# A change to a kernel

A Trainium2 kernel in raw Bass. Each change is traced through the code before it is run; then its result is given, and at the end why.

## The inputs

From the reference program:

~~~python
kernel_name = 'mk_macaron_d1_jaxref_r4_67c260'
~~~

The reference program's inputs, by name, type and shape:

~~~text
L0_attn_x: float32 [8, 1024, 256]
L0_attn_ln_g: float32 [256]
L0_attn_ln_b: float32 [256]
L0_attn_h1_w1: float32 [256, 1024]
L0_attn_h1_b1: float32 [1024]
L0_attn_h1_w2: float32 [1024, 256]
L0_attn_h1_b2: float32 [256]
L0_attn_h2_w1: float32 [256, 1024]
L0_attn_h2_b1: float32 [1024]
L0_attn_h2_w2: float32 [1024, 256]
L0_attn_h2_b2: float32 [256]
L0_attn_fm_w1: float32 [256, 1024]
L0_attn_fm_b1: float32 [1024]
L0_attn_fm_w2: float32 [1024, 256]
L0_attn_fm_b2: float32 [256]
L0_ffn_rms_w: float32 [256]
L0_ffn_gate_w: float32 [64, 256]
L0_ffn_w13: float32 [64, 256, 256]
L0_ffn_w2: float32 [64, 128, 256]
L0_ffn_sw_gate: float32 [256, 128]
L0_ffn_sw_up: float32 [256, 128]
L0_ffn_sw_down: float32 [128, 256]
~~~

## The kernel

This version passes the check below. Parts that the changes do not touch are left out, as marked.

~~~python
from contextlib import ExitStack
import concourse.bass as bass
import numpy as np
from concourse import mybir
fp32 = mybir.dt.float32
bf16 = mybir.dt.bfloat16
u32 = mybir.dt.uint32
ALU = mybir.AluOpType
ACT = mybir.ActivationFunctionType
AX = mybir.AxisListType
ds = bass.ds
P = 128
D = 256
KD = D // P
# ... lines 15 to 18 left out
GROUPS = TILES // GT
GW = GT * P
# ... lines 21 to 44 left out
def keep_turning(pe, out, zeros, times):
    for _ in range(times):
        pe.matmul(out, zeros[:, 0:P], zeros[:, :], start=True, stop=True)
def rows(ap, g, tiles=GT):
    v = ap.rearrange("(g t p) n -> g p t n", t=tiles, p=P)
    return v[ds(g, 1), :, :, :].rearrange("a p t n -> p (a t) n")
class Semaphores:
# ... lines 52 to 54 left out
    def take(self, gathers, late):
        if late:
            handle = self.spent.pop()
            self.late.append(handle)
            self.taken.append(handle)
# ... lines 60 to 68 left out
        self.taken.append(handle)
# ... lines 70 to 83 left out
class Kit:
    def __init__(self, nc, ctx, outer, tag):
        self.nc, self.ctx, self.outer, self.tag = nc, ctx, outer, tag
    def sb(self, name, shape, dt=fp32):
        return self.ctx.enter_context(self.nc.sbuf_tensor(f"{self.tag}_{name}", shape, dt))
    def ps(self, name, shape, dt=fp32):
        return self.ctx.enter_context(self.nc.psum_tensor(f"{self.tag}_{name}", shape, dt))
    def sem(self, name, gathers=False, late=False):
        return self.outer.take(gathers, late)
class Early:
    N, GATHERED = 4, 2
    def __init__(self, nc, kit, w):
        self.w, at = w, nc.sbuf_top - 5 * 4096
        def tiles(name, shape):
            nonlocal at
            out = []
            for s in range(self.N):
                out.append(nc.alloc_sbuf_tensor_at(f"early_{name}{s}", shape, fp32, offset=at))
                at += 4 * int(np.prod(shape[1:]))
            return out
        self.xg, self.w13, self.w2 = tiles("xg", [P, CH, D]), tiles("w13", [P, KD, 2 * INNER]), tiles("w2", [P, D])
# ... lines 105 to 110 left out
def dispatch(nc, outer, tag, consts, routing, x, w, xn_d, base_d, home, early):
    RX, RN, RB, F = 6, 4, 5, 2
    with ExitStack() as ctx:
        kit = Kit(nc, ctx, outer, tag)
        sb, ps, sem = kit.sb, kit.ps, kit.sem
# ... lines 116 to 122 left out
        xn_t = [sb(f"xn_t{s}", [P, KD, GW]) for s in range(F)]
        silu = [sb(f"silu{s}", [P, GW]) for s in range(F)]
        hidden = [sb(f"hidden{s}", [P, GW]) for s in range(F)]
# ... lines 126 to 134 left out
        before = [sb(f"before{s}", [P, GT, EXPERTS], bf16) for s in range(F)]
# ... lines 136 to 143 left out
        ps_t = [ps(f"ps_t{k}", [P, GW]) for k in range(KD)]
        ps_logits = ps_t[0][:, 0:GT * EXPERTS].rearrange("p (t e) -> p t e", t=GT)
        ps_place = ps("ps_place", [P, GT, EXPERTS])
        ps_gate, ps_up = ps("ps_gate", [P, GW]), ps("ps_up", [P, GW])
# ... lines 148 to 168 left out
        def _(sp):
# ... lines 170 to 205 left out
        def _(pool):
# ... lines 207 to 224 left out
            def counts(g):
                now, masks = before[g % F], either[g % F]
# ... lines 227 to 234 left out
                pool.tensor_tensor(before[(g + 1) % F][:, 0, :], now[:, GT - 1, :], masks[:, GT - 1, :], ALU.add).then_inc(carried, 1)
            pool.memset(before[0][:, 0, :], 0.0).then_inc(carried, 1)
# ... lines 237 to 263 left out
        def _(act):
# ... lines 265 to 277 left out
            def copy_turned(g):
# ... lines 279 to 281 left out
                for k in range(KD):
                    last = act.activation(xn_t[g % F][:, k, :], ps_t[k][:, :], ACT.Copy)
# ... lines 284 to 289 left out
            def tokens(g):
# ... lines 291 to 294 left out
                act.activation(token_of[s][:, :, :, 0, :], chosen[s][:, :, :, :], ACT.Copy, scale=consts["partition"][:, 0:1]).then_inc(token_ready, 1)
                for t in range(GT):
                    last = act.activation(token_of[s][:, :, t, 1, :], chosen[s][:, :, t, :], ACT.Copy, scale=float(g * GT + t))
# ... lines 298 to 300 left out
            act.activation(gate[:, :, :], ps_t[0][:, 0:KD * EXPERTS].rearrange("p (k e) -> p k e", k=KD), ACT.Copy).then_inc(gate_ready, 1)
# ... lines 302 to 314 left out
        def _(dve):
# ... lines 316 to 423 left out
        def _(pe):
            zeros = consts["zeros"]
            def turn(g):
                pe.wait_ge(weighed, g + 1)
                if g:
                    pe.wait_ge(index_done, GT * g)
                for k in range(KD):
                    for t in range(GT):
                        last = pe.transpose(ps_t[k][:, t * P:(t + 1) * P], xn[g % RN][:, t, k * P:(k + 1) * P], consts["eye"][:, :])
                last.then_inc(turned, 1)
# ... lines 434 to 454 left out
            def places(g):
# ... lines 456 to 459 left out
                for t in range(GT):
                    pe.matmul(ps_place[:, t, :], consts["earlier"][:, :], either[g % F][:, t, :], start=True, stop=False)
                    last = pe.matmul(ps_place[:, t, :], consts["ones"][:, :], before[g % F][:, t, :], start=False, stop=True)
# ... lines 463 to 479 left out
            turn(0)
            pe.wait_ge(sw_loaded, 16 * 3)
            for g in range(GROUPS):
                router(g)
                gate_up(g)
                if g + 1 < GROUPS:
                    turn(g + 1)
# ... lines 487 to 495 left out
def experts(nc, outer, tag, consts, routing, w, xn_d, y_d, home, early):
    R, F, X = 4, 2, 3
    fr = mybir.dt.float32r
    with ExitStack() as ctx:
        kit = Kit(nc, ctx, outer, tag)
        sb, ps, sem = kit.sb, kit.ps, kit.sem
        w13, w2, xg = early.w13, early.w2, early.xg
        w13_hi, w13_lo = [[sb(f"w13_{part}{s}", [P, KD, 2 * INNER], fr) for s in range(F)] for part in ("hi", "lo")]
        x_hi, x_lo = [[sb(f"x_{part}{s}", [P, KD, CAP], fr) for s in range(X)] for part in ("hi", "lo")]
# ... lines 505 to 523 left out
        def _(sp):
# ... lines 525 to 550 left out
        def _(pool):
# ... lines 552 to 561 left out
        def _(act):
            def round_weights(e):
# ... lines 564 to 569 left out
                act.activation(w13_hi[e % F][:, :, :], w13[e % R][:, :, :], ACT.Copy).then_inc(w_rounded, 1)
            def round_rows(e):
# ... lines 572 to 574 left out
                act.activation(x_hi[e % X][:, :, :], ps_t[e % F][:, :, :], ACT.Copy).then_inc(x_rounded, 1)
# ... lines 576 to 580 left out
            def copy_y(e):
# ... lines 582 to 584 left out
                act.activation(y[e % R][:, :, :], ps_y[e % F][:, :, :], ACT.Copy).then_inc(y_copied, 1)
# ... lines 586 to 607 left out
        def _(dve):
# ... lines 609 to 641 left out
        def _(pe):
            def turn(e):
                pe.wait_ge(rows_loaded[e % R], 2 * 16 * (e // R + 1))
                if e >= F:
                    pe.wait_ge(x_split, e - F + 1)
                for k in range(KD):
                    for c in range(CH):
                        last = pe.transpose(ps_t[e % F][:, k, c * P:(c + 1) * P], xg[e % R][:, c, k::KD], consts["eye"][:, :])
                last.then_inc(turned, 1)
# ... lines 651 to 674 left out
            turn(0)
            turn(1)
            gate_up(0)
            turn(2)
            for e in range(EXPERTS):
                if e + 3 < EXPERTS:
                    turn(e + 3)
# ... lines 682 to 684 left out
class Home:
# ... lines 686 to 688 left out
        sb, sem = self.kit.sb, self.kit.sem
# ... lines 690 to 696 left out
    def load(self, sp):
# ... lines 698 to 702 left out
        for s, name in enumerate(("h1", "h2", "fm")):
            sp.dma_start(self.b1[:, s, :], w[name + "_b1"].rearrange("(c p) -> p c", p=P), allow_slow_non_contiguous=True).then_inc(self.b_loaded, 16)
        for s, name in enumerate(("h1", "h2")):
# ... lines 706 to 709 left out
    def make_weights(self):
        fr = mybir.dt.float32r
        self.weights_at = -(-self.kit.nc.sbuf_base // 32) * 32
        self.w1 = [[self.kit.sb(f"w1_{m}_{part}", [P, KD, 1024], fr) for part in "hl"] for m in range(3)]
        self.w2 = [[self.kit.sb(f"w2_{m}_{part}", [P, 1024 // P, D], fr) for part in "hl"] for m in range(3)]
    def part(self, n, p):
        return (self.w1, self.w2)[n % 2][n // 2][p][:, :, :].rearrange("p a b -> p (a b)")
    def round(self, act, n):
        act.wait_ge(self.loaded[n], 16)
        act.activation(self.part(n, 0), self.room[:, n, :], ACT.Copy).then_inc(self.rounded, 1)
# ... lines 720 to 722 left out
def attention_to_end(nc, outer, tag, consts, routing, home, w, base_d, y_d, base1_d, xs_d, meta_d, y2_d, out):
    fr = mybir.dt.float32r
    FC = 1024 // P
    RING, GELUS, PARTS, LAG = 3, 2, 3, 2
    H1, H2, FM = range(3)
    PER = 3 * FC
    HALVES = GROUPS
    XR = 4
    CB = GT // 2
    CW = CB * P
    def item(j, pos):
        return pos if j == 0 else PER * j - FC + pos
# ... lines 735 to 741 stand in the diff
            uses[bank, j, what] = used[bank]
            used[bank] += 1
    for j in range(HALVES + 2):
        if j >= 2:
            if j != HALVES:
                take_work(j, TURN_X)
                take_work(j, LOGITS, (0,))
        if j <= HALVES:
            take_work(j, TURN_M)
        if j == HALVES:
            take_work(j, TURN_X)
            take_work(j, LOGITS, (0,))
        if j >= 2:
            take_work(j, PLACES, (0,))
        if j == 0:
            take_work(j, TURN_N)
# ... lines 758 to 769 stand in the diff
        w1, w2, b1, b2 = home.w1, home.w2, home.b1, home.b2
        g_row, b_row, b2_row = home.g_row, home.b_row, home.b2_row
# ... lines 772 to 781 stand in the diff
        state = [sb(f"state{s}", [P, KD, D]) for s in range(2)]
        zn = room[:, 0:4096].rearrange("p (j a t d) -> p j a t d", j=2, a=2, t=GT)
        x1 = room[:, 6144:10240].rearrange("p (j t d) -> p j t d", j=XR, t=GT)
        ye = room[:, 10240:12288].rearrange("p (t k d) -> p t k d", t=GT, k=2)
        t_rows = sb("t_rows", [P, GT, D])
        table_in = sb("table_in", [P, 1])
        x_bn, u_bn, p_bn = [sb(f"{c}_bn", [P, GT, 6]) for c in "xup"]
        x_mv, u_mv, p_mv = [sb(f"{c}_mv", [P, GT, 2]) for c in "xup"]
        u_eps, u_r1, p_eps, p_r1 = [sb(f"small{k}", [P, GT]) for k in range(4)]
# ... lines 791 to 796 left out
        xn_t = w2_rows[:, :, :].rearrange("p t d -> p (t d)").rearrange("p (k n) -> p k n", k=KD)
        place_in = scores[:, :, :].rearrange("p c n -> p (c n)")[:, 0:2 * GT * EXPERTS].rearrange("p (k t e) -> p k t e", k=2, t=GT)
# ... lines 799 to 804 left out
        before, carry = sb("before", [P, GT - 1, EXPERTS], bf16), [sb(f"carry{s}", [P, EXPERTS], bf16) for s in range(2)]
# ... lines 806 to 808 left out
        ring = [ps(f"ring{s}", [P, GW]) for s in range(RING)]
        acc = [ps(f"acc{s}", [P, GW]) for s in range(3)]
        work = [ps(f"work{s}", [P, GW]) for s in range(2)]
        def split_up(flat, first, count, size, form, **sizes):
            return [flat[:, first + s * size:first + (s + 1) * size].rearrange(form, **sizes) for s in range(count)]
# ... lines 814 to 822 left out
        e_silu, e_hidden = [[flat(tile, "p k d -> p (k d)")[:, s * CAP:(s + 1) * CAP] for s in range(EF)] for tile in state]
        xn_last = t_rows[:, :, :]
        who = gelu[0][:, 0:EXPERTS * CH].bitcast(u32).rearrange("p (e c) -> p e c", c=CH)
        ps_t = [ring[s][:, :].rearrange("p (k n) -> p k n", k=KD) for s in range(EF)]
        ps_gu = [bank[:, :].rearrange("p (a n) -> p a n", a=2) for bank in (ring[2], acc[0])]
        ps_y = [bank[:, :].rearrange("p (c d) -> p c d", c=CH) for bank in (acc[1], acc[2])]
        at = [home.weights_at]
        def over(name, shape):
            size = 4 * int(np.prod(shape[1:]))
            at[0] += size
            assert at[0] <= home.weights_at + 6 * 16384
            return nc.alloc_sbuf_tensor_at(f"final_{name}", shape, fp32, offset=at[0] - size)
        FR, FY, FF, FE, FS = 13, 4, 2, 4, 4
# ... lines 836 to 838 left out
        f_scale, f_shift, f_work, f_odds = [over(name, [P, TILES]) for name in ("scale", "shift", "work", "odds")]
        total += [over("total6", [P, GT, D]), over("total7", [P, GT, D]), xn, t_rows]
        total = [tile[:, :, :] for tile in total + [w2_rows] + over_hid]
# ... lines 842 to 845 left out
        xf_t = [over(f"xf_t{s}", [P, KD, GW]) for s in range(FF)]
        f_silu, f_hidden = [[over(f"{name}{s}", [P, GW]) for s in range(FF)] for name in ("silu", "hidden")]
        f_gate, f_up = [ring[0], ring[2]], [ring[1], acc[0]]
        f_down = [bank[:, :].rearrange("p (t d) -> p t d", t=2) for bank in (acc[1], acc[2])]
# ... lines 850 to 856 left out
        def f_turned_in(g):
            return acc[1:3] if g == 1 else work
        def over_by(g):
            if g < FE:
                return max(0, g - FF + 1)
            return FE if g < FE + FF else g - FF + 1
        def xn_of(h):
            return xn[:, :, :] if h < HALVES - 1 else xn_last
        def x1_of(j):
# ... lines 866 to 877 stand in the diff
        x_stored = [sem(f"x_stored{s}") for s in range(XR)]
        fills, xs_zeroed, y2_zeroed, meta_filled = sem("fills"), sem("xs_zeroed"), sem("y2_zeroed"), sem("meta_filled")
        o_stats, o_ready, o_rooted, o_scaled = sem("o_stats"), sem("o_ready"), sem("o_rooted"), sem("o_scaled")
        x_ready = sem("x_ready")
        normed, based, weighed, x_turned = sem("normed"), sem("based"), sem("weighed"), sem("x_turned")
        max_done, index_done, gap_done, expert_done = sem("max_done"), sem("index_done"), sem("gap_done"), sem("expert_done")
        chosen_done, either_ready, counted = sem("chosen_done"), sem("either_ready"), sem("counted")
        place_in_done, place_ready, slot_step, slots_ready = sem("place_in_done"), sem("place_ready"), sem("slot_step"), sem("slots_ready")
        xs_scattered, meta_scattered = [[sem(f"{name}{s}", gathers=True) for s in range(2)] for name in ("xs_scattered", "meta_scattered")]
# ... lines 887 to 904 left out
        work_full = [sem(f"work_full{s}") for s in range(2)]
        scores_out, masked, w2_ready, state_ready, t_gelu = sem("scores_out"), sem("masked"), sem("w2_ready"), sem("state_ready"), sem("t_gelu")
        def slots_landed(e):
            s = e % YR
            base_halves = HALVES // XR if s >= YR - XR else 0
            return slots_loaded[s], 16 * (base_halves + e // YR + 1)
        def total_landed(g):
            if g < 10:
                return total_loaded[g], 16
            return (x_stored[g - 10], 16 * ((HALVES - 2 - (g - 10) - 1) // XR + 2)) if g < FR else (total_loaded[g - FR], 16 * 2)
        def scattered(sems, h):
# ... lines 916 to 924 stand in the diff
            FILLS = 16
            SPAN = SLOTS // FILLS // P
            def load_base(j):
                if j >= XR:
                    sp.wait_ge(x_stored[j % XR], 16 * (j // XR))
                sp.dma_start(x1_of(j), rows(base_d, j)).then_inc(base_loaded[j % XR], 16)
            def store(j):
                sp.wait_ge(based, GT * (j + 1))
                sp.dma_start(rows(base1_d, j), x1_of(j)).then_inc(x_stored[j % XR], 16)
            def fill_zeros(dst, n, done):
                out = dst.rearrange("(n p r) (a d) -> n p (r a) d", n=FILLS, p=P, d=D // 2)
# ... lines 936 to 1037 left out
        def _(pool):
# ... lines 1039 to 1070 left out
            def counts(h):
                pool.wait_ge(either_ready, h + 1)
                pool.wait_ge(counted, 4 * h)
                for t in range(GT):
                    dst = before[:, t, :] if t < GT - 1 else carry[(h + 1) % 2][:, :]
                    src = before[:, t - 1, :] if t else carry[h % 2][:, :]
                    if t:
                        pool.wait_ge(counted, 4 * h + t)
                    pool.tensor_tensor(dst, src, either[:, t, :], ALU.add).then_inc(counted, 1)
# ... lines 1080 to 1103 left out
                xs, zs = x1_of(j), z_of(j)
                pool.wait_ge(n_ready, 8 * (j + 1))
                pool.wait_ge(z_ready, GT * (j + 1))
                for t in range(GT):
                    pool.tensor_tensor(xs[:, t, :], xs[:, t, :], zs[:, t, :], ALU.add).then_inc(sums_done, 1)
                pool.wait_ge(sums_done, 12 * j + 4)
                for t in range(GT):
                    pool.tensor_tensor(zs[:, t, :], zs[:, t, :], b_row[:, :], ALU.add).then_inc(sums_done, 1)
                for t in range(GT):
                    pool.tensor_tensor(xs[:, t, :], xs[:, t, :], b2_row[:, :], ALU.add).then_inc(sums_done, 1)
# ... lines 1114 to 1120 stand in the diff
            gather(0)
            pool.iota(spare_id, pattern=[[1, SLOTS // P]], base=2 * TOKENS, channel_multiplier=SLOTS // P).then_inc(fills, 1)
            pool.wait_ge(fills, 1)
            pool.iota(lane[:, :, :], pattern=[[TOKENS, 2], [P, GT]], base=0, channel_multiplier=1,
                      allow_small_or_imprecise_dtypes=True).then_inc(fills, 1)
            pool.memset(carry[0][:, :], 0.0).then_inc(fills, 1)
            first_roots()
            gather(1)
            sums(0)
# ... lines 1130 to 1184 left out
        def _(act):
            act.activation(table_in[:, :], consts["partition"][:, :], ACT.Gelu)
            def turned_hi(j, what, dst, ready):
                for k in range(KD):
                    act.wait_ge(work_full[k], work_use(k, j, what) + 1)
                    act.activation(dst[0][:, k, :], work[k][:, :], ACT.Copy).then_inc(ready, 1)
            def chunk(j, pos):
# ... lines 1192 to 1196 left out
                if n >= GELUS:
                    act.wait_ge(hid_ready, n - GELUS + 1)
                act.activation(gelu[n % GELUS][:, :], ring[n % RING][:, :], ACT.Gelu, bias=b1[:, m, c:c + 1]).then_inc(ring_free, 1)
# ... lines 1200 to 1211 left out
                for t in range(GT):
                    xs = x1_of(h)[:, t, :]
                    act.activation(xs, xs, ACT.Identity, bias=d[:, t:t + 1], scale=c[:, t:t + 1]).then_inc(based, 1)
            def copy_turned(j):
                for k in range(KD):
                    act.wait_ge(work_full[k], work_use(k, j, TURN_X) + 1)
                    act.activation(xn_t[:, k, :], work[k][:, :], ACT.Copy).then_inc(x_turned, 1)
            def copy_scores(j):
                if j >= 2:
# ... lines 1221 to 1229 stand in the diff
                for pos in range(PER if j else 2 * FC):
                    chunk(j, pos)
                    if j >= 2:
                        if pos == 6:
                            normalise(j - 2)
                        if pos == 7:
                            base_rows(j - 2)
                        if pos == 9:
                            copy_turned(j)
                    if pos == 13 and j:
                        turned_hi(j, TURN_M, m_t, m_hi)
                    if j == 0 and pos == 15:
                        turned_hi(0, TURN_N, n_t, n_hi)
# ... lines 1243 to 1248 left out
                    if j and pos == 22 and j + 1 < HALVES:
                        turned_hi(j, TURN_N, n_t, n_hi)
            turned_hi(0, TURN_M, n_t, n_hi)
# ... lines 1252 to 1261 left out
            def f_copy_turned(g):
                if over_by(g):
                    act.wait_ge(f_gate_up_ready, over_by(g))
                for k in range(KD):
                    act.wait_ge(f_turned, g + 1)
                    act.activation(xf_t[slot(g)][:, k, :], f_turned_in(g)[k][:, :], ACT.Copy).then_inc(xf_t_ready, 1)
# ... lines 1268 to 1272 left out
            def weigh_shared(wt):
                for k in range(KD):
                    act.activation(wt[:, k, :], wt[:, k, :], ACT.Copy, scale=home.rms_column[:, k:k + 1]).then_inc(sw_weighed, 1)
            normalise(HALVES - 2)
            turned_hi(HALVES, TURN_M, m_t, m_hi)
            for c in range(FC):
                chunk(HALVES, c)
# ... lines 1280 to 1290 left out
            def round_weights(e):
# ... lines 1292 to 1294 left out
                act.activation(w13_hi[e % EF], e_w13[e % WR], ACT.Copy).then_inc(we_rounded, 1)
            def round_rows(e):
# ... lines 1297 to 1299 left out
                act.activation(x_hi[e % EX], ps_t[e % EF], ACT.Copy).then_inc(xe_rounded, 1)
# ... lines 1301 to 1305 left out
            def copy_y(e):
# ... lines 1307 to 1309 left out
                act.activation(y[e % OR], ps_y[e % EF], ACT.Copy).then_inc(y_copied, 1)
# ... lines 1311 to 1352 left out
            def weigh_rows(first, last):
                for g in range(first, last):
# ... lines 1355 to 1357 left out
                    for k in range(2):
                        act.activation(y_rows[g % FY][:, k, t, :], y_rows[g % FY][:, k, t, :], ACT.Copy, scale=halves[:, k, i:i + 1]).then_inc(odds_ready, 1)
# ... lines 1360 to 1378 left out
        def _(dve):
# ... lines 1380 to 1390 left out
            def statistics(src, bn, mv, ready, j):
                for t in range(GT):
                    dve.bn_stats(bn[:, t, :], src[:, t, :]).then_inc(ready, 1)
# ... lines 1394 to 1405 left out
            def out_statistics(h, at, m):
                dve.wait_ge(acc_free, bank_use(at, m, 1) + 1)
# ... lines 1408 to 1422 left out
            def choose(j):
                h = j - 2
                logits = work[0][:, 0:GT * EXPERTS].rearrange("p (t e) -> p t e", t=GT)
                dve.wait_ge(work_full[0], work_use(0, j, LOGITS) + 1)
# ... lines 1427 to 1444 left out
            def places(j):
                h = j - 2
                counts_before = work[0][:, 0:GT * EXPERTS].rearrange("p (t e) -> p t e", t=GT)
                dve.wait_ge(work_full[0], work_use(0, j, PLACES) + 1)
# ... lines 1449 to 1451 left out
            def slots(h):
# ... lines 1453 to 1458 left out
                dve.tensor_scalar(spare_half[:, :, :], lane[:, :, :], 0.5, (SLOTS + h * GW) / 2, ALU.mult, ALU.add).then_inc(slot_step, 1)
                dve.tensor_scalar(row_id[h % 2][:, :, :], lane[:, :, :], float(h * GW), None, ALU.add).then_inc(slot_step, 1)
# ... lines 1461 to 1486 left out
            def n_first(j):
                if j >= 2:
                    for c in range(2):
                        dve.wait_ge(work_full[c], work_use(c, j - 2, T_SUM) + 1)
                for t in range(GT):
                    dve.scalar_tensor_tensor(n_of(j)[:, t, :], x1_of(j)[:, t, :], x_mv[:, t, 0:1], g_row[:, :], ALU.subtract, ALU.mult).then_inc(n_ready, 1)
            def n_second(j):
                if j:
                    dve.wait_ge(z_ready, GT * (j + 1))
                for t in range(GT):
                    dve.wait_ge(n_ready, 8 * j + t + 1)
                    dve.scalar_tensor_tensor(n_of(j)[:, t, :], n_of(j)[:, t, :], x_rr[:, t:t + 1], b_row[:, :], ALU.mult, ALU.add).then_inc(n_ready, 1)
            def t_statistics(j):
                dve.wait_ge(t_gelu, 2 * (j + 1))
                statistics(t_rows, u_bn, u_mv, u_stats, j)
            def residual_first(j):
                dve.wait_ge(u_scales, j + 1)
                for t in range(GT):
                    dve.scalar_tensor_tensor(t_rows[:, t, :], t_rows[:, t, :], u_mv[:, t, 0:1], g_row[:, :], ALU.subtract, ALU.mult).then_inc(t_step, 1)
            def residual_second(j):
                dve.wait_ge(sums_done, 12 * (j + 1))
                for t in range(GT):
                    dve.wait_ge(t_step, 16 * j + t + 1)
                    dve.scalar_tensor_tensor(t_rows[:, t, :], t_rows[:, t, :], u_r1[:, t:t + 1], z_of(j)[:, t, :], ALU.mult, ALU.add).then_inc(t_step, 1)
            def p_statistics(j):
                dve.wait_ge(t_step, 16 * j + 8)
                statistics(t_rows, p_bn, p_mv, p_stats, j)
            def m_first(j):
                dve.wait_ge(p_scales, j + 1)
                for t in range(GT):
                    dve.scalar_tensor_tensor(t_rows[:, t, :], t_rows[:, t, :], p_mv[:, t, 0:1], g_row[:, :], ALU.subtract, ALU.mult).then_inc(t_step, 1)
            def m_second(j):
                for t in range(GT):
                    dve.wait_ge(t_step, 16 * j + 8 + t + 1)
                    dve.scalar_tensor_tensor(t_rows[:, t, :], t_rows[:, t, :], p_r1[:, t:t + 1], b_row[:, :], ALU.mult, ALU.add).then_inc(t_step, 1)
            def turned_lo(j, what, dst, hi_count, hi_sem, ready):
                for k in range(KD):
                    dve.wait_ge(hi_sem, hi_count + k + 1)
                    dve.tensor_tensor(dst[1][:, k, :], work[k][:, :], dst[0][:, k, :].bitcast(fp32), ALU.subtract).then_inc(ready, 1)
            def rest(j, pos):
# ... lines 1527 to 1530 left out
                dve.tensor_tensor(hid[n % PARTS][1][:, :], gelu[n % GELUS][:, :], hid[n % PARTS][0][:, :].bitcast(fp32), ALU.subtract).then_inc(hid_ready, 1)
            def bank_summed(at, m, k):
                if k == 0:
                    dve.wait_ge(acc_full, bank_use(at, m, 0) // 2 + 1)
                else:
                    dve.wait_ge(hid_used, item(at, m * FC + FC - 1) + 1)
            def project(j, m):
                if j and m == H1:
                    for c in range(2):
                        dve.wait_ge(work_full[c], work_use(c, j - 1, T_SUM) + 1)
                for k in range(KD):
                    e = bank_use(j, m, k)
                    bank_summed(j, m, k)
                    dve.tensor_scalar(proj[:, m, k, :], acc[e % 3][:, :], b2[:, m, k:k + 1], None, ALU.add).then_inc(acc_free, 1)
            def add_out(j, at, m):
                dve.wait_ge(sums_done, 12 * (j + 1))
                for k in range(2):
                    e = bank_use(at, m, k)
                    bank_summed(at, m, k)
                    xs = x1_of(j)[:, 2 * k:2 * k + 2, :]
                    dve.tensor_tensor(xs, xs, acc[e % 3][:, :].rearrange("p (t d) -> p t d", t=2), ALU.add).then_inc(acc_free, 1)
            def copy_w2_rows(j):
# ... lines 1553 to 1570 stand in the diff
                    if h >= 0 and pos == 1:
                        add_out(h, j - 1, FM)
                    rest(j, pos)
                    if j:
                        if pos == 0:
                            t_statistics(j - 1)
                        if pos == 3:
                            residual_first(j - 1)
                        if pos == 4:
                            residual_second(j - 1)
# ... lines 1581 to 1586 left out
                        if pos == 13:
                            turned_lo(j, TURN_M, m_t, 2 * (j - 1), m_hi, m_lo)
# ... lines 1589 to 1607 left out
                            row_statistics(j + 1)
                        if pos == (16 if j else 11):
                            make_z(j + 1)
                        if pos == (18 if j else 13):
                            n_first(j + 1)
                        if pos == (20 if j else 14):
                            n_second(j + 1)
                    if pos == 9:
                        project(j, H1)
                    if j == 0 and pos == 15:
# ... lines 1618 to 1630 stand in the diff
                rows_x = x1_of(0)[:, t, :]
                dve.wait_ge(first_rows[t], gathered + 16 * 2)
                dve.scalar_tensor_tensor(rows_x, ye[:, t, 0, :], routing["halves"][:, t, 0:1], rows_x, ALU.mult, ALU.add).then_inc(added, 1)
                dve.wait_ge(added, 2 * t + 1)
                dve.scalar_tensor_tensor(rows_x, ye[:, t, 1, :], routing["halves"][:, t, 1:2], rows_x, ALU.mult, ALU.add).then_inc(added, 1)
                dve.wait_ge(added, 2 * t + 2)
                dve.bn_stats(x_bn[:, t, :], rows_x).then_inc(x_stats, 1)
                dve.wait_ge(x_stats, 2 * t + 1)
                dve.bn_aggr(x_mv[:, t, :], x_bn[:, t, :]).then_inc(x_stats, 1)
            def first_centred(t):
                dve.wait_ge(x_stats, 2 * t + 2)
                dve.scalar_tensor_tensor(n_of(0)[:, t, :], x1_of(0)[:, t, :], x_mv[:, t, 0:1], g_row[:, :], ALU.subtract, ALU.mult).then_inc(n_ready, 1)
# ... lines 1643 to 1655 left out
            turned_lo(0, TURN_M, n_t, 0, n_hi, n_lo)
# ... lines 1657 to 1668 left out
            turned_lo(HALVES, TURN_M, m_t, 2 * last, m_hi, m_lo)
# ... lines 1670 to 1704 left out
            def f_add_rows(g, part, rows_first):
                xs, ys, tiles = total_of(g), y_rows[g % FY], (2 * part, 2 * part + 1) if part == 0 or g == GROUPS - 1 else (2 * part,)
# ... lines 1707 to 1711 left out
                for t in tiles:
                    i = g * GT + t
                    dve.scalar_tensor_tensor(xs[:, t, :], ys[:, 0, t, :], halves[:, 0, i:i + 1], xs[:, t, :], ALU.mult, ALU.add).then_inc(f_first, 1)
                for t in tiles:
# ... lines 1716 to 1756 left out
            for t in range(GT):
                dst = before[:, t, :] if t < GT - 1 else carry[(last + 1) % 2][:, :]
                src = before[:, t - 1, :] if t else carry[last % 2][:, :]
                if t:
                    dve.wait_ge(counted, 4 * last + t)
                dve.tensor_tensor(dst, src, either[:, t, :], ALU.add).then_inc(counted, 1)
# ... lines 1763 to 1789 left out
            f_shared_hidden(FE)
            for g, due in zip(range(FE, GROUPS), halves_due):
                if g + 1 < GROUPS:
                    f_shared_hidden(g + 1)
                    f_add_shared(g, rows_first=False)
                for n in range(rows_done, rows_done + due):
                    f_add_rows(n // 2, n % 2, rows_first=n // 2 >= GROUPS - 1)
                rows_done += due
            f_add_shared(GROUPS - 1, rows_first=True)
        @block.tensor
        def _(pe):
            TERMS = ((0, 0), (1, 0), (0, 1))
            def turn(src, emptied, count):
                for k in range(KD):
                    if emptied is not None:
                        pe.wait_ge(emptied, count + k + 1)
                    for t in range(GT):
                        last = pe.transpose(work[k][:, t * P:(t + 1) * P], src[:, t, k * P:(k + 1) * P], consts["eye"][:, :])
                    last.then_inc(work_full[k], 1)
            def up(j, pos, m=None):
                m, c, n = pos // FC if m is None else m, pos % FC, item(j, pos)
                rows_t = m_t if m == FM else n_t
                if n >= RING:
                    pe.wait_ge(ring_free, n - RING + 1)
                q = 0
                for k in range(KD):
                    for wp, xp in TERMS:
                        last = pe.matmul(ring[n % RING][:, :], w1[m][wp][:, k, c * P:(c + 1) * P], rows_t[xp][:, k, :], start=(q == 0), stop=(q == 2 * len(TERMS) - 1))
# ... lines 1818 to 1822 left out
            def down(j, pos, m=None):
                slot = pos // FC
                m, c, n = slot if m is None else m, pos % FC, item(j, pos)
                s = n % PARTS
                pe.wait_ge(hid_ready, n + 1)
                if m == FM:
                    for t in range(GT):
# ... lines 1830 to 1832 left out
                        for q, (wp, xp) in enumerate(TERMS):
# ... lines 1834 to 1837 left out
                else:
                    for k in range(KD):
# ... lines 1840 to 1842 left out
                        for q, (wp, xp) in enumerate(TERMS):
# ... lines 1844 to 1847 left out
            def turn_x(j, emptied, count):
# ... lines 1849 to 1852 left out
                for k in range(KD):
                    pe.wait_ge(emptied[k], count[k])
                    for t in range(GT):
                        last = pe.transpose(work[k][:, t * P:(t + 1) * P], xn_of(j - 2)[:, t, k * P:(k + 1) * P], consts["eye"][:, :])
                    last.then_inc(work_full[k], 1)
            def router(j):
                pe.wait_ge(x_turned, KD * (j - 1))
                for t in range(GT):
                    for k in range(KD):
                        last = pe.matmul(work[0][:, t * EXPERTS:(t + 1) * EXPERTS], xn_t[:, k, t * P:(t + 1) * P], gate[:, k, :], start=(k == 0), stop=(k == KD - 1))
                last.then_inc(work_full[0], 1)
            def place_tiles(j, emptied, count):
                h = j - 2
                pe.wait_ge(counted, 4 * (h + 1))
                pe.wait_ge(emptied, count)
                for t in range(GT):
                    out = work[0][:, t * EXPERTS:(t + 1) * EXPERTS]
                    pe.matmul(out, consts["earlier"][:, :], either[:, t, :], start=True, stop=False)
                    last = pe.matmul(out, consts["ones"][:, :], before[:, t - 1, :] if t else carry[h % 2][:, :], start=False, stop=True)
                last.then_inc(work_full[0], 1)
            def score_tiles(j):
                pe.wait_ge(acc_free, bank_use(j, H2, 1) + 1)
                for c in range(2):
                    if j == 0:
                        pe.wait_ge(n_lo, 2 + c + 1)
                    elif j >= 2 and c == 0:
# ... lines 1879 to 1887 stand in the diff
                    pe.wait_ge(scores_out, 2 * j + c + 1)
                    for t in range(2):
# ... lines 1890 to 1918 stand in the diff
                for pos in range(positions):
                    if pos == 0:
                        pe.wait_ge(n_lo, 2 * (j + 1))
                    if pos == 2 * FC:
                        pe.wait_ge(m_lo, 2 * j)
                    up(j, pos)
                    if pos >= LAG:
                        down(j, pos - LAG)
                    elif j > 1:
                        down(j - 1, PER - LAG + pos)
                    if j:
                        if j >= 2 and pos == 9:
                            turn_x(j, (n_lo, n_lo), (2 * j + 1, 2 * j + 2))
                        if j >= 2 and pos == 10:
                            router(j)
                        if pos == 13:
                            pe.wait_ge(t_step, 16 * j)
                            if j == 1:
                                turn(t_rows, t_gelu, 0)
                            else:
                                pe.wait_ge(index_done, GT * (j - 1))
                                turn(t_rows, x_turned, KD * (j - 2))
                        if j >= 2 and pos == 15:
                            place_tiles(j, m_lo, 2 * (j - 1) + 1)
                        if pos == 18:
                            score_tiles(j)
# ... lines 1945 to 1952 stand in the diff
                            turn(n_of(j + 1), t_gelu, 2 * j)
                if j == 0:
                    for pos in range(2 * FC - LAG, 2 * FC):
                        down(0, pos)
                    pe.wait_ge(n_ready, 8 * 2)
# ... lines 1958 to 1964 stand in the diff
            pe.wait_ge(n_ready, 8)
            turn(n_of(0), None, 0)
            for j in range(HALVES):
                iteration(j)
            for c in range(LAG):
                down(HALVES - 1, PER - LAG + c)
            pe.wait_ge(t_step, 16 * HALVES)
            turn(t_rows, t_gelu, 2 * (HALVES - 1))
            pe.wait_ge(m_lo, 2 * HALVES)
# ... lines 1974 to 1999 left out
            def f_gate_up(g):
# ... lines 2001 to 2003 left out
                for wt, dst in ((sw_gate, f_gate[slot(g)]), (sw_up, f_up[slot(g)])):
                    for k in range(KD):
                        last = pe.matmul(dst[:, :], wt[:, k, :], xf_t[slot(g)][:, k, :], start=(k == 0), stop=(k == KD - 1))
# ... lines 2007 to 2094 left out
def constants(nc, ctx, outer, affine):
    kit = Kit(nc, ctx, outer, "const")
    sb = kit.sb
# ... lines 2098 to 2105 left out
    with ExitStack() as own:
        block = own.enter_context(nc.Block())
        @block.gpsimd
        def _(pool):
# ... lines 2110 to 2155 left out
_ATTN = ["x", "ln_g", "ln_b"] + [f"{m}_{p}" for m in ("h1", "h2", "fm") for p in ("w1", "b1", "w2", "b2")]
# ... lines 2157 to 2173 left out
~~~

## The check

Each version is built for the chip and then run in the instruction-level simulator with its race detector on. The run must end, and the outputs must be finite and agree with the reference within bounds. A version can fail by a data race, a semaphore race, a deadlock, NaN or inf, wrong values, a read of memory that it has not written, or a refusal by the build. The simulator fills memory that was never written with NaN and refuses most reads of bytes that still belong to an earlier tile.

## Change 1, to the kernel above

~~~diff
--- before.py
+++ after.py
@@ -735,7 +735,7 @@
     def bank_use(j, m, k):
         q = m if j == 0 else 3 * j - 1 + m
         return 2 * q + k
-    TURN_M, TURN_N, SCORES, W2_ROWS, STATE, T_SUM, TURN_X, LOGITS, PLACES = range(9)
+    TURN_M, TURN_N, SCORES, W2_ROWS, STATE, THIRD_STATE, T_SUM, TURN_X, LOGITS, PLACES = range(10)
     used, uses = [0, 0], {}
     def take_work(j, what, banks=(0, 1)):
         for bank in banks:
@@ -758,12 +758,18 @@
         if j < HALVES:
             take_work(j, SCORES)
             take_work(j, W2_ROWS, (0, 1) if j % 2 == 0 else (0,))
-            take_work(j, STATE, (0, 1) if j % 2 == 0 else (0,))
+            take_work(j, STATE)
+            if j % 2 == 0:
+                take_work(j, THIRD_STATE, (0,))
             take_work(j, T_SUM)
         if 0 < j < HALVES - 1:
             take_work(j, TURN_N)
     def work_use(bank, j, what):
         return uses[bank, j, what]
+    def joined(j, pair):
+        return pair == j % 2
+    def score_blocks(j, pair):
+        return ((0, CW, 0), (CW, P, 1)) if joined(j, pair) else ((0, P, 0), (P, P, 1))
     with ExitStack() as ctx:
         kit = Kit(nc, ctx, outer, tag)
         sb, ps, sem = kit.sb, kit.ps, kit.sem
@@ -772,10 +778,10 @@
         room = home.room[:, :, :].rearrange("p n a -> p (n a)")
         n_t = [sb(f"n_t_{part}", [P, KD, GW], fr) for part in "hl"]
         m_t = [sb(f"m_t_{part}", [P, KD, GW], fr) for part in "hl"]
-        gelu = [sb(f"gelu{s}", [P, GW]) for s in range(GELUS)]
         hid_pair = [sb(f"hid{s}", [P, 2, GW], fr) for s in range(PARTS)]
         hid = [[pair[:, part, :] for part in range(2)] for pair in hid_pair]
         over_hid = [nc.alloc_sbuf_tensor_at(f"final_total{11 + s}", [P, GT, D], fp32, offset=nc.sbuf_base - 2 * 4 * 2 * GW + s * 4 * 2 * GW) for s in range(2)]
+        gelu = [sb(f"gelu{s}", [P, GW]) for s in range(GELUS)]
         proj = room[:, 4096:6144].rearrange("p (m k n) -> p m k n", m=2, k=KD)
         w2_rows = sb("w2_rows", [P, GT, D])
         scores = sb("scores", [P, 2, CW + P])
@@ -866,12 +872,17 @@
             return x1[:, j % XR, :, :]
         def total_of(g):
             return total[g % FR] if g < HALVES - 2 else x1_of(g)
+        def t_order(j):
+            return (1, 0) if j % 2 == 0 else (0, 1)
         def z_of(j):
             return zn[:, j % 2, 0, :, :]
         def n_of(j):
             return zn[:, j % 2, 1, :, :]
-        def state_of(j, chunk):
-            return state[(2 * (j % 2) + chunk) % 2]
+        early_state, late_state = [t_rows[:, 2 * c:2 * c + 2, :] for c in range(2)]
+        def state_after(j, n):
+            if j % 2 == 0:
+                return (early_state, state[0], state[1])[n]
+            return (state[0], late_state, state[1])[n]
         base_loaded = [sem(f"base_loaded{s}") for s in range(XR)]
         rows_loaded, added = sem("rows_loaded", gathers=True), sem("added")
         first_rows, gathered = routing["gathered"], 2 * 16 * EXPERTS // GT
@@ -916,9 +927,9 @@
             return sems[h % 2], 16 * 2 * GT * (h // 2 + 1)
         state_count = [0]
         for j in range(HALVES):
-            state_count.append(state_count[-1] + (2 if j % 2 == 0 else 1))
+            state_count.append(state_count[-1] + (3 if j % 2 == 0 else 2))
         def w2_count(j):
-            return state_count[j]
+            return state_count[j] - j
         block = ctx.enter_context(nc.Block())
         @block.sync
         def _(sp):
@@ -1114,7 +1125,7 @@
             def mask(j):
                 for c in range(2):
                     pool.wait_ge(scores_out, 2 * j + c + 1)
-                    for lo in (0, CW):
+                    for lo, _, _ in score_blocks(j, c):
                         tile = scores[:, c, lo:lo + P]
                         pool.affine_select(out=tile, in_=tile, compare_op=ALU.is_ge, fill=0.0, base=0,
                                            pattern=[[1, P]], channel_multiplier=-1).then_inc(masked, 1)
@@ -1221,9 +1232,10 @@
                     act.wait_ge(place_ready, j - 1)
                 for c in range(2):
                     act.wait_ge(work_full[c], work_use(c, j, SCORES) + 1)
-                    act.activation(scores[:, c, :], work[c][:, 0:CW + P], ACT.Copy).then_inc(scores_out, 1)
+                    wide = CW + P if joined(j, c) else CW
+                    act.activation(scores[:, c, 0:wide], work[c][:, 0:wide], ACT.Copy).then_inc(scores_out, 1)
             def gelu_t(j):
-                for c in range(2):
+                for c in t_order(j):
                     act.wait_ge(work_full[c], work_use(c, j, T_SUM) + 1)
                     act.activation(t_rows[:, 2 * c:2 * c + 2, :], work[c][:, :].rearrange("p (t d) -> p t d", t=2), ACT.Gelu).then_inc(t_gelu, 1)
             def iteration(j):
@@ -1553,18 +1565,18 @@
                 for c in range(2 - j % 2):
                     dve.wait_ge(work_full[c], work_use(c, j, W2_ROWS) + 1)
                     dve.tensor_copy(w2_rows[:, 2 * c:2 * c + 2, :], work[c][:, :].rearrange("p (t d) -> p t d", t=2)).then_inc(w2_ready, 1)
-            def add_state(j):
-                for c in range(2 - j % 2):
-                    dve.wait_ge(work_full[c], work_use(c, j, STATE) + 1)
-                    if j:
-                        for bank in range(2):
-                            dve.wait_ge(work_full[bank], work_use(bank, j - 1, T_SUM) + 1)
-                    dst, src = state_of(j, c), work[c][:, :].rearrange("p (k d) -> p k d", k=KD)
-                    if j % 2 == 0 and c == 0:
-                        dve.tensor_copy(dst[:, :, :], src).then_inc(state_ready, 1)
-                    else:
-                        dve.wait_ge(state_ready, state_count[j] + c)
-                        dve.tensor_tensor(dst[:, :, :], src, state_of(j, c - 1)[:, :, :], ALU.add).then_inc(state_ready, 1)
+            def add_state(j, n):
+                bank, what = (0, THIRD_STATE) if n == 2 else (n, STATE)
+                dve.wait_ge(work_full[bank], work_use(bank, j, what) + 1)
+                if j and n == 0:
+                    for c in range(2):
+                        dve.wait_ge(work_full[c], work_use(c, j - 1, T_SUM) + 1)
+                dst, src = state_after(j, n), work[bank][:, :].rearrange("p (k d) -> p k d", k=KD)
+                if j % 2 == 0 and n == 0:
+                    dve.tensor_copy(dst[:, :, :], src).then_inc(state_ready, 1)
+                else:
+                    dve.wait_ge(state_ready, state_count[j] + n)
+                    dve.tensor_tensor(dst[:, :, :], src, state_after(j, n - 1)[:, :, :], ALU.add).then_inc(state_ready, 1)
             def iteration(j):
                 more, h = j + 1 < HALVES, j - 2
                 for pos in range(PER if j else 2 * FC):
@@ -1618,13 +1630,17 @@
                         project(0, H2)
                         turned_lo(0, TURN_N, n_t, 2, n_hi, n_lo)
                         copy_w2_rows(0)
-                        add_state(0)
+                        for n in range(3):
+                            add_state(0, n)
                     if pos == 17:
                         project(j, H2)
                     if pos == 19:
                         copy_w2_rows(j)
                     if pos == 20:
-                        add_state(j)
+                        add_state(j, 0)
+                        add_state(j, 1)
+                    if pos == 21 and j % 2 == 0:
+                        add_state(j, 2)
                     if j and pos == 22 and more:
                         turned_lo(j, TURN_N, n_t, 2 * (j + 1), n_hi, n_lo)
             def first_tile(t):
@@ -1879,9 +1895,10 @@
                         pe.wait_ge(place_in_done, j - 1)
                     else:
                         pe.wait_ge(m_lo, 2 * (j - 1) + c + 1)
-                    for lo, width, s in ((0, CW, 2 * c), (CW, P, 2 * c + 1)):
+                    for lo, width, s in score_blocks(j, c):
+                        at = (2 * c + s) * P
                         for k in range(KD):
-                            last = pe.matmul(work[c][:, lo:lo + width], proj[:, 1, k, s * P:(s + 1) * P], proj[:, 0, k, 2 * (c + 1) * P - width:2 * (c + 1) * P], start=(k == 0), stop=(k == KD - 1))
+                            last = pe.matmul(work[c][:, lo:lo + width], proj[:, 1, k, at:at + P], proj[:, 0, k, at:at + width], start=(k == 0), stop=(k == KD - 1))
                     last.then_inc(work_full[c], 1)
             def turn_w2(j):
                 for c in range(2 - j % 2):
@@ -1890,29 +1907,40 @@
                         for k in range(KD):
                             last = pe.transpose(work[c][:, (t * KD + k) * P:(t * KD + k + 1) * P], proj[:, 1, k, (2 * c + t) * P:(2 * c + t + 1) * P], consts["eye"][:, :])
                     last.then_inc(work_full[c], 1)
-            def state_tiles(j):
-                for c in range(2 - j % 2):
-                    pe.wait_ge(w2_ready, w2_count(j) + c + 1)
-                    for k in range(KD):
-                        for s in range(2):
-                            last = pe.matmul(work[c][:, k * D:(k + 1) * D], w2_rows[:, 2 * c + s, k * P:(k + 1) * P], n_of(j)[:, 2 * c + s, :], start=(s == 0), stop=(s == 1))
-                    last.then_inc(work_full[c], 1)
+            def state_tiles(j, n):
+                if j % 2 == 0:
+                    bank, tiles, copied = ((0, (0, 1), 1), (1, (2,), 2), (0, (3,), 2))[n]
+                else:
+                    bank, tiles, copied = ((0, (0,), 1), (1, (1,), 1))[n]
+                pe.wait_ge(w2_ready, w2_count(j) + copied)
+                if n == 2:
+                    pe.wait_ge(state_ready, state_count[j] + 1)
+                if j % 2 and n == 1:
+                    pe.wait_ge(scores_out, 2 * j + 2)
+                for k in range(KD):
+                    for s in tiles:
+                        last = pe.matmul(work[bank][:, k * D:(k + 1) * D], w2_rows[:, s, k * P:(k + 1) * P], n_of(j)[:, s, :], start=(s == tiles[0]), stop=(s == tiles[-1]))
+                last.then_inc(work_full[bank], 1)
             def t_tiles(j):
-                for c in range(2):
-                    before = j % 2 or c
-                    if j % 2 == 0 or c == 0:
+                for c in t_order(j):
+                    if j % 2 == 0:
+                        pe.wait_ge(state_ready, state_count[j] + (2 if c else 3))
+                    else:
                         pe.wait_ge(state_ready, state_count[j] + c + 1)
-                    else:
-                        pe.wait_ge(state_ready, state_count[j] + 1)
                     pe.wait_ge(masked, 4 * j + 2 * c + 2)
                     for d in range(2):
-                        out = work[c][:, d * D:(d + 1) * D]
-                        for s in range(d + 1):
-                            last = pe.matmul(out, scores[:, c, d * P:(d + 1) * P] if s == 0 else scores[:, c, CW:CW + P], n_of(j)[:, 2 * c + s, :],
-                                             start=(s == 0), stop=(s == d and not before))
-                        if before:
+                        t, out = 2 * c + d, work[c][:, d * D:(d + 1) * D]
+                        if joined(j, c):
+                            seen = None if j % 2 == 0 else state_after(j, 1)
+                            parts = [(scores[:, c, d * P:(d + 1) * P], 2 * c)] + ([(scores[:, c, CW:CW + P], 2 * c + 1)] if d else [])
+                        else:
+                            seen = state_after(j, d) if c else state_after(j, d - 1)
+                            parts = [(scores[:, c, d * P:(d + 1) * P], t)]
+                        for n, (weights, s) in enumerate(parts):
+                            last = pe.matmul(out, weights, n_of(j)[:, s, :], start=(n == 0), stop=(seen is None and n == len(parts) - 1))
+                        if seen is not None:
                             for k in range(KD):
-                                last = pe.matmul(out, proj[:, 0, k, (2 * c + d) * P:(2 * c + d + 1) * P], state_of(j, c - 1)[:, k, :], start=False, stop=(k == KD - 1))
+                                last = pe.matmul(out, proj[:, 0, k, t * P:(t + 1) * P], seen[:, k, :], start=False, stop=(k == KD - 1))
                     last.then_inc(work_full[c], 1)
             def iteration(j):
                 positions = PER if j else 2 * FC
@@ -1945,8 +1973,11 @@
                         if pos == 19:
                             turn_w2(j)
                         if pos == 20:
-                            state_tiles(j)
+                            state_tiles(j, 0)
+                            state_tiles(j, 1)
                         if pos == 21:
+                            if j % 2 == 0:
+                                state_tiles(j, 2)
                             t_tiles(j)
                         if pos == 22 and j + 1 < HALVES:
                             pe.wait_ge(n_ready, 8 * (j + 2))
@@ -1958,7 +1989,8 @@
                     turn(n_of(1), n_lo, 0)
                     score_tiles(0)
                     turn_w2(0)
-                    state_tiles(0)
+                    for n in range(3):
+                        state_tiles(0, n)
                     t_tiles(0)
             pe.wait_ge(added, 6)
             keep_turning(pe, acc[2][:, 0:D], consts["zeros"], 30)
~~~

### Trace

1. Hunks in order.
- Work bookkeeping: adds `THIRD_STATE` (bank 0, even j) and takes `STATE` on both banks for every j; adds `joined` and `score_blocks`.
- Allocation: `gelu` moves after `hid_pair`/`over_hid`.
- State names: `state_of` goes; `t_order`, `early_state`, `late_state` (the two halves of `t_rows`) and `state_after` come.
- Counts: `state_count` grows by 3/2 instead of 2/1; `w2_count` becomes `state_count[j] - j`.
- Pool: `mask` walks `score_blocks`.
- ACT: `copy_scores` copies 256 or 384 columns; `gelu_t` walks `t_order`.
- DVE: `add_state(j, n)`, called at positions 20 and 21, with three calls at j = 0.
- PE: `score_tiles` blocks, `state_tiles(j, n)`, and `t_tiles` in `t_order`; their calls in `iteration`.

2. Does the `gelu` move break `over_hid`? It is placed at `nc.sbuf_base - 2 * 4 * 2 * GW + ...`, so it must follow the hid pairs directly. `hid_pair` is still allocated immediately before it, so `over_hid` covers the last two pairs. The total size does not change. `who` follows `gelu[0]` by name. Closed.

3. Counts. `state_count` is 0, 3, 5, 8. `w2_count` is 0, 2, 3, 5. `copy_w2_rows` increments `range(2 - j % 2)` times: 2, 1, 2. These agree. Bank 0 uses per even j are SCORES, W2_ROWS, STATE, THIRD_STATE, T_SUM; PE issues score, turn_w2, n=0, n=2, t in that order. For odd j, bank 1 has SCORES, STATE, T_SUM, which matches `work_full[1]`.

4. Arithmetic of the states. For even j, n=0 sums tiles 0 and 1 into `early_state`, n=1 adds tile 2 into `state[0]`, and n=2 adds tile 3 into `state[1]`. Pair 1 then reads `state_after(j, d)`: the state before tile 2 and before tile 3. Pair 0 is joined with no prior state. For odd j, `state_after(j, -1)` is the tuple's last entry, `state[1]`, the carry of the even half. n=0 adds tile 0 into `state[0]`, n=1 adds tile 1 into `late_state`. Pair 0 uses -1 and 0; joined pair 1 uses `late_state`. The shapes are [P, 2, 256] throughout. The values are right.

5. Scores. A joined pair writes columns 0:256 and 256:384, with `proj[:, 0, k, at:at + width]` covering both tiles, then the second tile. An unjoined pair writes 0:128 and 128:256. `copy_scores` copies 384 or 256, `mask` touches the block starts 0 and 256, or 0 and 128, and `t_tiles` reads only those. No unwritten column is read. `masked` still rises four per j.

6. Is a state written over `t_rows` while something still reads the rows? PE transposes `t_rows` at position 13. `add_state(j, 0)` waits for `work_full` of STATE, incremented by a later PE matmul; the Trainium skill (TensorE) states that matmuls start and complete in program order. The transposes are done. Afterwards `gelu_t` overwrites halves: in even j, half 0 comes second, after T_SUM bank 0, which PE issues after its reads of `early_state`. In odd j, `late_state` lies in half 1, read by PE before T_SUM bank 1. DVE's reads of the earlier state finish before the `state_ready` counts that PE waits on. Closed.

7. Bank reuse inside the new state code. Even n=2 waits `state_ready, state_count[j] + 1`, so bank 0 has been drained. Even `t_tiles` waits +2 for bank 1 and +3 for bank 0. Odd n=1 waits `scores_out, 2 * j + 2` before it overwrites scores in bank 1. Odd `t_tiles` waits +1 and +2. State rewrites wait on the earlier T_SUM on both banks at n=0. All of these close.

8. Cycles? At position 20 DVE serves n=0 and n=1, which PE issues at 20. PE's n=2 at position 21 needs only `state_count[j] + 1`, already given. DVE serves n=2 at 21, and PE's `t_tiles` follows. At j=0 both sides make three calls in order. The printed lines show no cycle.

9. `gelu_t` changes the meaning of single `t_gelu` counts. Who waits on intermediate ones? `turn(src, emptied, count)` does `pe.wait_ge(emptied, count + k + 1)` before transposing into `work[k]`. With `t_gelu`, count+1 formerly meant bank 0 drained and count+2 meant both.

10. The call `turn(t_rows, t_gelu, 0)` at j=1: the first wait accepts 1, which now says bank 1 was drained at j=0. But `pe.wait_ge(t_step, 16 * j)` precedes it, and `t_step` comes after `t_statistics`, which waits `t_gelu, 2 * (j + 1)` for its own index 0, that is 2. Bank 0 is drained too. The final `turn(t_rows, t_gelu, 2 * (HALVES - 1))` also waits on `t_step, 16 * HALVES`. Both close.

11. The call `turn(n_of(j + 1), t_gelu, 2 * j)` at position 22, j=2. The loop has this trip: `total_loaded` and FR=13 with `HALVES - 2` put HALVES well above 3. After j=1, `t_gelu` is 4. At j=2 `t_order` is (1, 0): ACT reads `work[1]` and raises it to 5, then waits T_SUM on bank 0, reads `work[0]`, and raises it to 6. PE for k=0 waits only for 5, then transposes `n_of(3)` into `work[0]`. Nothing in that count covers ACT's read of `work[0]`.

12. Does another wait order it? The one just before is `pe.wait_ge(n_ready, 8 * (j + 2))`: `n_first(3)` waits T_SUM of j-2 = 1 and `n_second(3)` waits `z_ready` and its own `n_ready`; neither depends on the j=2 gelu. `up(2, 22)` waits `ring_free` for item n-3 (position 19), and `down(2, 20)` waits `hid_ready` for position 20; the `gelu_t` depends on PE's position 21 tiles. ACT's exact call line for `gelu_t` is left out, but it must drain after those tiles. Reading T_SUM bank 0 thus has no order before the k=0 transposes. For odd j the order (0, 1) leaves the wait right.

13. Consequence: PE writes `work[0]` while ACT may read it or has not yet read it. The Trainium skill (PSUM) says a TensorE write and a ScalarE access to one bank × quadrant at once is a `PSUM_COLLISION`, and nothing arbitrates. With the race detector on, the missing edge is itself reportable; overwritten sums would follow on a late read.

14. Weighing: everything in steps 2 to 8 closes. The single fault is the unreversed `t_gelu` count at position 22 of even j from 2 on, a PE write against an ACT read of `work[0]`. It is unordered on every run of the code, whatever the timing. The forecast is a data race.

Verdict before the run: it fails with a data race (chance of passing: 5 in 100).

### Result

The version failed with a data race.

~~~text
PsumBankConflict: PSUM bank conflict (core 0): Activation READ(attention_work0) and the earlier PE WRITE(attention_work0) both use PSUM bank 6, partitions 0-31, and nothing orders them: the earlier instruction is PE instruction #2936 and engine Activation is only synchronized with PE instructions through #2917.
Prior Instruction I-20175 :  PE Matmult wait:S[signal156]>=5 out=[dt.float32@attention_work0_set:[[512, 128], [1, 128]]] in=[dt.float32@const_eye_set:[[128, 128], [1, 128]], dt.float32@home_room_set+3072:[[12288, 128], [1, 128]]] start_tensor_calc=True stop_tensor_calc=True is_transpose=True tile_size=(128, 128) tile_position=(0, 0) 
Current Instruction I-10293 : ACT Activation wait:S[signal150]>=22 out=[dt.float32@attention_t_rows_set:[[1024, 128], [1, 512]]] in=[dt.float32@attention_work0_set:[[512, 128], [1, 512]], 0, 1, 0] func=ActivationFunctionType.Gelu  update:S[signal156]++1
~~~

## Trying a fix

Steps 9, 11 and 12 found this fault. The prior PE transpose waits `signal156 >= 5`, matching `t_gelu` at j=2, k=0. The unordered Activation Gelu reads `attention_work0` (bank 6) and supplies the sixth increment. PE must await 6 there; step 10 clears the other `t_gelu` turns.

~~~diff
--- before.py
+++ after.py
@@ -1982,4 +1982,6 @@
                         if pos == 22 and j + 1 < HALVES:
                             pe.wait_ge(n_ready, 8 * (j + 2))
+                            if j % 2 == 0:
+                                pe.wait_ge(t_gelu, 2 * j + 2)
                             turn(n_of(j + 1), t_gelu, 2 * j)
                 if j == 0:
~~~

On even j, the added count includes both Gelu reads before PE overwrites either work bank. The reversed order stays, and odd j keeps its separate waits. No new deadlock is expected: both T_SUM tiles precede position 22, and the k=1 transpose already needed the same count. The remaining risk is a second fault hidden by the first, in the states placed over `t_rows` or in left-out lines. Chance of passing: 86 in 100.

The patched version passed the check.

The run confirms that the added wait for `2 * j + 2` on even j removes the conflict, and no second fault showed; the patched version was not run on a chip. It cures the fault: ACT's read of `work[0]` now precedes PE's transposes. The reversed order stays. What it leaves unused is the early release of bank 1, whose transposes could overlap the Gelu on bank 0 if PE visited bank 1 first.

## Why change 1 failed

An intermediate count says that a given bank is drained only if the wait is numbered by the order in which the raising engine drains the banks. `turn` numbers its waits by its own order, k = 0 and then 1. Before the change `gelu_t` used `range(2)`, so the wait for `count + k + 1` in `turn` matched bank k at every j.

A chip could be harmed, depending on timing: the Trainium skill's PSUM page says colliding accesses raise `PSUM_COLLISION` and colliding reads mostly get wrong data, and a write that lands before the read replaces T_SUM anyway (not run).

The trace in hindsight. The forecast was right. Steps 9, 11 and 12 decided it, with the same bank, the same wait of 5 and the same j=2.

Step 3 is false in "Bank 0 uses per even j are SCORES, W2_ROWS, STATE, THIRD_STATE, T_SUM": j=2 also takes TURN_X, LOGITS, TURN_M and PLACES, which make T_SUM the ninth, and then TURN_N, the write in the message; j=0 also takes TURN_M and TURN_N. Its "bank 1 has SCORES, STATE, T_SUM" for odd j likewise omits TURN_M, TURN_X from j=3 on, and TURN_N where taken. The order conclusion survives.

Step 11 guessed HALVES, whose value is in left-out lines, from printed uses of it; the message's wait of 5 settles that the j=2 trip runs. Step 12 leaned on the unseen place of the `gelu_t` call, and the message confirms the missing edge. Step 10's closures stand on printed `t_step` waits, and the patched version passed with those two calls unchanged.

To carry over. When a change alters the order in which one engine finishes with several buffers under a shared counter, recheck every wait on an intermediate value of that counter for which buffer it now releases.
